# A change to a kernel

A Trainium2 kernel in raw Bass. Each change is traced through the code before it is run; then its result is given, and at the end why.

## The kernel

This version passes the check below. Parts that the changes do not touch are left out, as marked.

~~~python
import concourse.bass as bass
from concourse import mybir
from contextlib import ExitStack
F32 = mybir.dt.float32
F32R = mybir.dt.float32r
F16 = mybir.dt.float16
I32 = mybir.dt.int32
U32 = mybir.dt.uint32
U16 = mybir.dt.uint16
ALU = mybir.AluOpType
ACT = mybir.ActivationFunctionType
AX = mybir.AxisListType
EPS = 1e-5
ROUND = 12582912.0
RSQRT_MAGIC = 1597463007
class Steps:
    def __init__(self, engine, semaphore):
        self.engine, self.semaphore, self.count, self.turns = engine, semaphore, 0, None
    def did(self, instruction):
        instruction.then_inc(self.semaphore, 1)
        self.count += 1
    def join(self):
        self.engine.wait_ge(self.semaphore, self.count if self.turns is None else self.turns + self.count)
    def enter(self, index, first, per_turn):
        self.turns, self.start, self.per_turn = (index - first) * per_turn, self.count, per_turn
    def leave(self, trips):
        assert self.count - self.start == self.per_turn, (self.count, self.start)
        self.turns, self.count = None, self.start + self.per_turn * trips
def gps_layer(nc, x, src, dst, edge_weight1, mW1, mb1, ln_g, ln_b, mW2, mb2, uW1, ub1, uW2, ub2,
              Wqkv, Wout, bout, gamma, beta, Wr, br, W1, b1, W2, b2, out):
    N, D = x.shape
    E = src.shape[0]
    NP = 125
    NB = N // NP
    EC = E // NP
    KD = D // 128
    G = 2
    UE = 128 * G
    TURN = 10
    UNITS = -(-((E + NB * (UE - 1)) // UE) // TURN) * TURN
    TILES = UNITS * G
    SC = 20
    HD = 64
    NQ = Wqkv.shape[0] // 3
    HEADS = NQ // HD
    QC = NQ // 128
    NE, _, HID = W1.shape
    HC = HID // 128
    TOPK = 2
    SLOT_TILES = (TOPK * N + NE * 127) // 128
    KT = TOPK * NB
    HR = NP + 2
    assert NP * NB == N and NP * EC == E and SLOT_TILES % 2 == 0 and D == 256
    dst_table = nc.dram_tensor("dst_table", [N, D], F32).ap()
    sorted_edges = nc.dram_tensor("sorted_edges", [128 * TILES, 4], F32).ap()
    expert_in = nc.dram_tensor("expert_in", [SLOT_TILES * 128, D], F32).ap()
    expert_out = nc.dram_tensor("expert_out", [SLOT_TILES * 128, D], F32).ap()
    ctx = ExitStack()
    with ctx:
        def sem(name):
            return ctx.enter_context(nc.semaphore(name))
        base = (nc.sbuf_base + 31) // 32 * 32
        place, size_of, filled, cursor = {}, {}, {}, [base]
        def region(name, size):
            place[name], size_of[name], filled[name] = cursor[0], size, 0
            cursor[0] += (size + 31) // 32 * 32
        def at(name, shape, dt, owner, byte=0):
            return nc.alloc_sbuf_tensor_at(name, shape, dt, offset=place[owner] + byte)
        def nbytes(shape, dt):
            n = {F16: 2, U16: 2}.get(dt, 4)
            for k in shape[1:]:
                n *= k
            return (n + 31) // 32 * 32
        def inside(name, shape, dt, owner):
            t = at(name, shape, dt, owner, filled[owner])
            filled[owner] += nbytes(shape, dt)
            assert filled[owner] <= size_of[owner], (owner, name, filled[owner])
            return t
        NODE = NB * D * 4
        region("res", NODE)
        region("blocks", NODE)
        assert KD * 128 == D
        region("turned", NODE)
        region("src_hi", NODE)
        region("src_lo", NODE)
        region("edges", TILES * 16 + 512)
        region("work", 34 * 1024)
        region("weights", 32 * 1024)
        region("small", 9600)
        ctx.enter_context(nc.sbuf_tensor("arena", [128, (cursor[0] - base) // 4], F32))
# ... lines 91 to 93 left out
        xnT = at("xnT_t", [128, NB, KD, 128], F32, "turned")
        src_hi = at("src_hi_t", [128, NB, D], F32R, "src_hi")
        src_lo = at("src_lo_t", [128, NB, D], F32R, "src_lo")
        recs = at("recs_t", [128, TILES, 4], F32, "edges")
        rec_sb = at("rec_sb_t", [128, EC, 4], F32, "edges")
        place_u = at("place_u_t", [128, EC], U16, "edges", EC * 16)
        assert 128 * TILES < 65536
        onehot = at("onehot_t", [128, NB, EC], F16, "turned")
        masked = at("masked_t", [128, NB, EC], U16, "turned")
        scanned = at("scanned_t", [128, NB * EC], F16, "work")
        src_i = at("src_i_t", [128, EC], I32, "blocks")
        dst_i = at("dst_i_t", [128, EC], I32, "blocks", 2048)
        blk_f = at("blk_f_t", [128, EC], F32, "blocks", 4096)
        row_f = at("row_f_t", [128, EC], F32, "blocks", 6144)
        rank_f = at("rank_f_t", [128, EC], F32, "blocks", 8192)
        pos_i = at("pos_i_t", [128, EC], I32, "blocks", 10240)
        blk_h = at("blk_h_t", [128, EC], F16, "blocks", 22528)
        low_i = at("low_i_t", [128, EC], I32, "blocks", 12288)
        top_i = at("top_i_t", [128, EC], I32, "blocks", 14336)
        d2_r = at("d2_r_t", [128, EC], F32R, "blocks", 16384)
        d2_f = at("d2_f_t", [128, EC], F32, "blocks", 18432)
        unit_le = at("unit_le_t", [1, UNITS, NB], F16, "work")
        defaults = at("defaults_t", [128, TILES // 10, 4], F32, "blocks", 23552)
        bias_bc = at("bias_bc_t", [128, D], F32, "work", 32768)
        bout_bc = at("bout_bc_t", [128, D], F32, "work", 33792)
# ... lines 119 to 129 left out
        SPLIT = (KD * G - 1) * 128
# ... lines 131 to 137 left out
        x2T = [at(f"x2T{i}", [128, KD, NP], F32, "work", NODE + 1024 * i) for i in range(2)]
        assert 8192 + 4096 * 2 <= NODE
        w1_sb = at("w1_sb_t", [128, NE, KD, HID], F32, "src_hi")
        b1_bc = at("b1_bc_t", [128, NE, HID], F32, "src_hi", 32768)
# ... lines 142 to 171 left out
        iota = s("iota", [128, 256])
        earlier = s("earlier", [128, 128])
        ones = s("ones", [128, 128])
# ... lines 175 to 188 left out
        stats = s("stats", [128, NB, 6])
        meanvar = s("meanvar", [128, NB, 2])
        rstd = s("rstd", [128, NB])
        rowcnt = s("rowcnt", [128, NB])
        cum = s("cum", [128, NB])
        ints = at("ints", [128, NB], I32, "blocks", 24704)
        prefix = s("prefix", [128, NB])
# ... lines 196 to 204 left out
        scat_idx = s("scat_idx", [128, 2, SC], I32)
# ... lines 206 to 239 left out
        scat_rec = inside("scat_rec", [128, 2, SC, 4], F32, "small")
        ps = ctx.enter_context(nc.psum_tensor("ps", [128, 8, 512], F32))
        def bank(b, n=512, rows=128, first=0):
            return ps[0:rows, b, first:first + n]
        edges_in, x_in, mw1_in, bw_in = sem("edges_in"), sem("x_in"), sem("mw1_in"), sem("bw_in")
        wmix_in, small_in, upd_w_in, uw1_in = sem("wmix_in"), sem("small_in"), sem("upd_w_in"), sem("uw1_in")
        defaults_out, zeros_out, recs_in = sem("defaults_out"), sem("zeros_out"), sem("recs_in")
        consts, fills, ident_ok = sem("consts"), sem("fills"), sem("ident_ok")
        dve_step, act_step, pool_step = sem("dve_step"), sem("act_step"), sem("pool_step")
        wT_ps, wT_sb = sem("wT_ps"), sem("wT_sb")
        rowcnt_ok, counts_ps, pos_ok, units_ok = sem("rowcnt_ok"), sem("counts_ps"), sem("pos_ok"), sem("units_ok")
        scattered = [sem(f"scattered{h}") for h in range(2)]
# ... lines 252 to 274 left out
        slot_out = [sem(f"slot_out{k}") for k in range(2)]
        sxT_ps, sxT_sb, sh_ps, sh_pre, sh_sb, shT_ps, shT_lead, shT_sb, sy_ps, sy_sb = (sem(n) for n in (
            "sxT_ps", "sxT_sb", "sh_ps", "sh_pre", "sh_sb", "shT_ps", "shT_lead", "shT_sb", "sy_ps", "sy_sb"))
        pick_in = [sem(f"pick_in{k}") for k in range(4)]
        w2_lead_ok, w2_rest_ok = sem("w2_lead_ok"), sem("w2_rest_ok")
        picked, final_ok, stored = sem("picked"), sem("final_ok"), sem("stored")
        N_CONST, N_FILL = 4, 2
        N_DST = [(NB + 1) // 2, NB // 2]
        SMALL = 9
        CH = [list(range(t, min(t + 4, NB))) for t in range(0, NB, 4)]
        LAST = UNITS + 9
        def here(m, count):
            return not isinstance(m, int) or 0 <= m < count
        def steps(engine, body, first, last, trips_lo, trips_hi, turn):
            for n in range(first, turn * trips_lo):
                body(n, n % turn)
            with engine.Fori(trips_lo, trips_hi) as i:
                for k in range(turn):
                    body(turn * i + k, k)
            for n in range(turn * trips_hi, last):
                body(n, n % turn)
        def after(engine, semaphore, count):
            if not isinstance(count, int) or count > 0:
                engine.wait_ge(semaphore, count)
        def registers(engine, table, first, count, largest):
            _, values = nc.values_load_multi_w_load_instructions(
                table[0:1, bass.ds(first, count)], engines=[engine], min_val=0, max_val=largest,
                skip_runtime_bounds_check_because="the table is written with a minimum against its largest index")
            return values
        def load_blocks(engine, blk, first, k, count):
            if isinstance(first, int):
                skip = max(0, -first)
                first, k, count = first + skip, k + skip, min(count - skip, UNITS - first - skip)
                if count <= 0:
                    return
            blk.update(zip(range(k, k + count), registers(engine, unit_blk, first, count, NB - 1)))
        def load_experts(engine, ex, n, k):
            if k == 0:
                for name, first in (("wide", n), ("late", n - 2)):
                    if isinstance(n, int):
                        low, high = max(first, 0), min(first + 4, SLOT_TILES)
                    else:
                        low, high = first, first + 4
                    if isinstance(n, int) and high <= low:
                        continue
                    count = high - low if isinstance(n, int) else 4
                    skip = low - first if isinstance(n, int) else 0
                    for j, v in enumerate(registers(engine, tile_e, low, count, NE - 1)):
                        ex[name, skip + j] = v
        block = ctx.enter_context(nc.Block())
        @block.sync
        def _(sp):
            sp.dma_start(src_i[0:NP, :], src.rearrange("(p c) -> p c", p=NP)).then_inc(edges_in, 16)
            sp.dma_start(dst_i[0:NP, :], dst.rearrange("(p c) -> p c", p=NP)).then_inc(edges_in, 16)
            sp.dma_start(d2_f[0:NP, :], edge_weight1.rearrange("(p c) a -> p (c a)", p=NP)).then_inc(edges_in, 16)
            sp.dma_start(wkv_nat[:], Wqkv[NQ:3 * NQ, :].rearrange("(q p) c -> p q c", p=128)).then_inc(wmix_in, 16)
            sp.dma_start(wout_nat[:], Wout.rearrange("(o p) f -> p o f", p=128)).then_inc(wmix_in, 16)
            sp.dma_start(wq_nat[:], Wqkv[0:NQ, :].rearrange("(q p) c -> p q c", p=128)).then_inc(wmix_in, 16)
            sp.dma_start(res[0:NP], x.rearrange("(p t) d -> p t d", p=NP)).then_inc(x_in, 16)
            for k in range(KD):
                sp.dma_start(mw1_sb[:, k], mW1[0:2 * D, :].rearrange("(a k p) n -> k p a n", a=2, p=128)[k])\
                  .then_inc(mw1_in, 16)
            sp.dma_start(bw[0:1, :], mb1.rearrange("(a n) -> a n", a=1)).then_inc(bw_in, 16)
            sp.dma_start(bw[1:2, :], mW1[2 * D:2 * D + 1, :]).then_inc(bw_in, 16)
            sp.dma_start(w2c_raw[:], mW2.rearrange("(k p) n -> p k n", p=128)).then_inc(small_in, 16)
            with nc.allow_non_contiguous_dma("vectors of 256 values, one value a partition"):
                for t, v in ((g_col, ln_g), (b_col, ln_b), (ub1_col, ub1), (gamma_col, gamma), (beta_col, beta)):
                    sp.dma_start(t[:], v.rearrange("(k p) -> p k", p=128)).then_inc(small_in, 16)
                sp.dma_start(mb2_bc[:], mb2.partition_broadcast(128)).then_inc(small_in, 16)
                sp.dma_start(wr_sb[:], Wr.rearrange("(k p) e -> p k e", p=128)).then_inc(small_in, 16)
                sp.dma_start(br_bc[:], br.partition_broadcast(128)).then_inc(small_in, 16)
            sp.dma_start(bias_bc[:], ub2.partition_broadcast(128)).then_inc(upd_w_in, 16)
            sp.dma_start(bout_bc[:], bout.partition_broadcast(128)).then_inc(upd_w_in, 16)
            sp.dma_start(uw2_sb[:], uW2.rearrange("(k p) n -> p k n", p=128)).then_inc(upd_w_in, 16)
            sp.wait_ge(fills, N_FILL)
            reps = 10
            sp.dma_start(sorted_edges.rearrange("(p a b) f -> p a (b f)", p=128, a=reps),
                         defaults[:].rearrange("p b f -> p (b f)").unsqueeze(1)
                         .broadcast_to([128, reps, TILES // 10 * 4])).then_inc(defaults_out, 16)
            reps = SLOT_TILES * D // 2048
            sp.dma_start(expert_in.rearrange("(p s) d -> p (s d)", p=128).rearrange("p (a b) -> p a b", a=reps),
                         zero_rows[:].unsqueeze(1).broadcast_to([128, reps, 2048])).then_inc(zeros_out, 16)
            for t in range(NB):
                sp.wait_ge(dst_sb, t + 1)
                sp.dma_start(dst_table.rearrange("(p t) d -> p t d", p=NP)[:, t, :], dst_stage[t % 2][0:NP, :])\
                  .then_inc(dst_out[t % 2], 16)
            sp.wait_ge(mixG_sb, KD)
            sp.dma_start(uw1_sb[:], uW1.rearrange("(k p) n -> p k n", p=128)).then_inc(uw1_in, 16)
            for h in range(2):
                sp.wait_ge(scattered[h], 16 * EC // 2)
            sp.dma_start(recs[:], sorted_edges.rearrange("(p t) f -> p t f", p=128)).then_inc(recs_in, 16)
            sp.wait_ge(pre_ps, UNITS)
            for e in range(NE):
                sp.dma_start(w1_sb[:, e], W1[e].rearrange("(k p) h -> p k h", p=128)).then_inc(w1_in, 16)
            sp.dma_start(b1_bc[:].rearrange("p e h -> p (e h)"),
                         b1.rearrange("e h -> (e h)").partition_broadcast(128)).then_inc(w1_in, 16)
            sp.wait_ge(x2_ok, NB)
            for e in range(NE):
                sp.dma_start(w2_sb[:, e], W2[e].rearrange("(k p) n -> p k n", p=128)).then_inc(w2_in, 16)
            sp.dma_start(b2_bc[:].rearrange("p e n -> p (e n)"),
                         b2.rearrange("e n -> (e n)").partition_broadcast(128)).then_inc(w2_in, 16)
            sp.wait_ge(sent, 16 * KT)
            def slots_step(n, k):
                after(sp, sxT_ps, n - 3)
                sp.dma_start(slot_x[k][:], expert_in[bass.ts(n, 128), :]).then_inc(slot_in[k], 16)
            steps(sp, slots_step, 0, SLOT_TILES, 1, SLOT_TILES // 4, 4)
            for g in range(5):
                sp.wait_ge(final_ok, 5 * (g + 1))
                sp.dma_start(out.rearrange("(p t) d -> p t d", p=NP)[:, 5 * g:5 * g + 5, :],
                             res[0:NP, 5 * g:5 * g + 5, :]).then_inc(stored, 16)
            sp.wait_ge(stored, 16 * 5)
        @block.gpsimd
        def _(pool):
            st = Steps(pool, pool_step)
            st.did(pool.iota(iota[:], [[1, 256]], channel_multiplier=0, allow_small_or_imprecise_dtypes=True))
            st.did(pool.memset(ident[:], 0.0))
            st.did(pool.memset(ones[:], 1.0))
            st.did(pool.memset(eps_col[:], EPS))
            st.did(pool.memset(defaults[:], 0.0))
            st.join()
            pool.affine_select(out=ident[:], in_=ident[:], compare_op=ALU.not_equal, fill=1.0, base=0,
                               pattern=[[-1, 128]], channel_multiplier=1).then_inc(consts, 1)
            pool.affine_select(out=earlier[:], in_=ones[:], compare_op=ALU.is_gt, fill=0.0, base=0,
                               pattern=[[1, 128]], channel_multiplier=-1).then_inc(consts, 1)
            st.did(pool.affine_select(out=bw_sel[:], in_=ones[0:2, :], compare_op=ALU.is_ge, fill=0.0, base=0,
                                      pattern=[[1, 128]], channel_multiplier=-NP))
            pool.memset(defaults[:, :, 1:2], -1.0).then_inc(fills, 1)
            pool.memset(zero_rows[:], 0.0).then_inc(fills, 1)
            st.join()
            pool.affine_select(out=bw_sel[:], in_=bw_sel[:], compare_op=ALU.is_ge, fill=0.0, base=NP - 1,
                               pattern=[[-1, 128]], channel_multiplier=NP).then_inc(consts, 1)
            pool.memset(eps2_col[:], EPS * EPS).then_inc(consts, 1)
            pool.wait_ge(pos_ok, 1)
            pool.wait_ge(defaults_out, 16)
            def carry_wait(k):
                st.did(pool.tensor_tensor(fence[:, k:k + 1], eps_col[0:1, :], eps_col[0:1, :], ALU.add))
            def scatter_group(i):
                for h in range(2):
                    after(pool, scattered[h], i * 16 * SC)
                    st.did(pool.tensor_copy(scat_idx[0:NP, h, :], place_u[0:NP, bass.ds(SC * (2 * i + h), SC)]))
                    st.did(pool.tensor_copy(scat_rec[0:NP, h], rec_sb[0:NP, bass.ds(SC * (2 * i + h), SC), :]))
                    st.join()
                    carry_wait(h)
                    for c in range(SC):
                        pool.indirect_dma_start(
                            out=sorted_edges, out_offset=bass.IndirectOffsetOnAxis(scat_idx[0:NP, h, c:c + 1], 0),
                            in_=scat_rec[0:NP, h, c, :], in_offset=None).then_inc(scattered[h], 16)
            scatter_group(0)
            pool.wait_ge(pos_ok, 2)
            with pool.Fori(1, EC // (2 * SC)) as i:
                st.enter(i, 1, 6)
                scatter_group(i)
            st.leave(EC // (2 * SC) - 1)
            pool.wait_ge(recs_in, 16)
            pool.wait_ge(mixG_sb, KD)
            for i in range(2):
                pool.wait_ge(dst_out[i], 16 * N_DST[i])
            HALF = TURN // 2
            LATER = 3
            def edge_weights(m, k):
                if here(m, UNITS):
                    after(pool, sum_ps, m - TURN + 1)
                    pool.tensor_tensor(hot[:, k, :, NP:HR], recs[:, bass.ds(G * m, G), 2:4],
                                       ones[:, 0:G * 2].rearrange("p (a b) -> p a b", a=G), ALU.mult)\
                        .then_inc(hot_weight, 1)
            def edge_group(i):
                for k in range(TURN):
                    half = k // HALF
                    if k % HALF == 0:
                        for q in range(k, k + HALF):
                            after(pool, row_in[q], 32 * i)
                        st.did(pool.tensor_copy(stage_idx[:, half, :],
                                                recs[:, bass.ds(G * (TURN * i + k), TURN), 0]))
                        st.join()
                    after(pool, msg1n_sb, TURN * (i - 1) + k + 1)
# ... lines 450 to 468 left out
            for k in range(TOPK):
                for t in range(NB):
                    pool.indirect_dma_start(
                        out=expert_in, out_offset=bass.IndirectOffsetOnAxis(slot_i[0:NP, k, t:t + 1], 0),
                        in_=xm[0:NP, t, :], in_offset=None).then_inc(sent, 16)
            def slots_step(n, k):
                pool.wait_ge(sy_sb, n + 1)
                pool.dma_start(expert_out[bass.ts(n, 128), :], slot_y[k % 2][:]).then_inc(slot_out[k % 2], 16)
            steps(pool, slots_step, 0, SLOT_TILES, 1, SLOT_TILES // 4, 4)
            for i in range(2):
                pool.wait_ge(slot_out[i], 16 * SLOT_TILES // 2)
            for t in range(NB):
                if t >= 4:
                    pool.wait_ge(picked, t - 3)
                for k in range(TOPK):
                    pool.indirect_dma_start(
                        out=pick[t % 4][0:NP, k, :], out_offset=None, in_=expert_out,
                        in_offset=bass.IndirectOffsetOnAxis(slot_i[0:NP, k, t:t + 1], 0))\
                        .then_inc(pick_in[t % 4], 16)
        @block.tensor
        def _(pe):
            def turn(out_, in_, rows):
                return pe.transpose(out_, in_, ident[0:rows, 0:rows])
            pe.wait_ge(consts, N_CONST)
            pe.wait_ge(wmix_in, 48)
            for c in range(KD):
                for q in range(2 * QC):
                    m = turn(bank(4 - 2 * c + q // 4, 128, first=q % 4 * 128), wkv_nat[:, q, c * 128:c * 128 + 128], 128)
                m.then_inc(wT_ps, 1)
            for j in range(QC):
                for o in range(KD):
                    m = turn(bank(j // 2, 128, first=j % 2 * D + o * 128), wout_nat[:, o, j * 128:j * 128 + 128], 128)
            m.then_inc(wT_ps, 1)
            pe.wait_ge(rowcnt_ok, 1)
            pe.matmul(bank(6, NB), earlier[0:NP, :], rowcnt[0:NP, :], start=True, stop=True)
            pe.matmul(bank(6, NB, first=32), ones[0:NP, :], rowcnt[0:NP, :], start=True, stop=True).then_inc(counts_ps, 1)
            pe.wait_ge(wrg_ok, 1)
            for k in range(KD):
                pe.matmul(bank(7, NE, first=256), ones[:], wrc[:, k, :], start=(k == 0), stop=(k == KD - 1))
            for k in range(KD):
                m = pe.matmul(bank(7, NE, first=288), beta_bc[:, k, :], wr_sb[:, k, :], start=(k == 0), stop=(k == KD - 1))
            for k in range(KD):
# ... lines 511 to 516 left out
            def turn_xn(t):
                pe.wait_ge(xn_ok, t + 1)
                if t >= 2:
                    pe.wait_ge(xnT_sb, t - 1)
                for k in range(KD):
                    m = turn(bank(t % 2, NP, first=k * NP), xn[0:NP, t, k * 128:k * 128 + 128], NP)
                m.then_inc(xnT_ps, 1)
            def tables(t):
# ... lines 525 to 528 left out
                for a in range(2):
                    o = bank(2 + 2 * a + t % 2, D)
                    for k in range(KD):
                        m = pe.matmul(o, xnT[:, t, k, :], mw1_sb[:, k, a, :], start=(k == 0),
                                      stop=(a == 1 and k == KD - 1))
                    if a == 0:
                        pe.matmul(o, bw_sel[:], bw[:], start=False, stop=True)
# ... lines 536 to 543 left out
            def dots(t):
                pe.wait_ge(kn_ok, t + 1)
                pe.wait_ge(v_sb, t + 1)
                for j in range(QC):
                    m = pe.matmul(bank(6, 128, first=128 * j), v_n[t % 2][0:NP, j * 128:j * 128 + 128],
                                  k_n[t % 2][0:NP, j * 128:j * 128 + 128], start=(t == 0 and j == 0), stop=(t == NB - 1),
                                  skip_group_check=True)
                m.then_inc(dots_ps, 1)
# ... lines 552 to 664 left out
            def turn_sums(c):
                if c >= 1:
                    pe.wait_ge(aggT_sb, c)
                for k in range(KD):
                    for i, t in enumerate(CH[c]):
                        m = turn(bank(k, NP, first=i * NP), agg[0:NP, t, k * 128:k * 128 + 128], NP)
                m.then_inc(aggT_ps, 1)
            def hidden(c):
                pe.wait_ge(aggT_sb, c + 1)
                if c >= 1:
                    pe.wait_ge(hid_pre, c)
                for f in range(KD):
                    for k in range(KD):
                        m = pe.matmul(bank(2 + f, len(CH[c]) * NP), uw1_sb[:, KD + k, f * 128:f * 128 + 128],
                                      aggT[c % 2][:, k, 0:len(CH[c]), :], start=(k == 0), stop=(k == KD - 1))
                m.then_inc(hid_ps, 1)
            def turn_x2(t):
                pe.wait_ge(x2_ok, t + 1)
                if t >= 1:
                    pe.wait_ge(x2T_sb, t)
                for k in range(KD):
                    m = turn(bank(6, NP, first=k * NP), res[0:NP, t, k * 128:k * 128 + 128], NP)
                m.then_inc(x2T_ps, 1)
            def route(t):
                pe.wait_ge(x2T_sb, t + 1)
                for k in range(KD):
                    m = pe.matmul(bank(7, NE, rows=NP, first=t * NE), x2T[t % 2][:, k, :], wrc[:, k, :],
                                  start=(k == 0), stop=(k == KD - 1))
                m.then_inc(logit_ps, 1)
# ... lines 694 to 716 left out
            pe.matmul(bank(3, NE * KT, rows=NP), earlier[0:NP, 0:NP], flat, start=True, stop=True)
            pe.matmul(bank(4, NE * KT, rows=NP), ones[0:NP, 0:NP], flat, start=True, stop=True).then_inc(route_ps, 1)
            pe.wait_ge(w1_in, 16 * (NE + 1))
            pe.wait_ge(w2_rest_ok, NE)
# ... lines 721 to 762 left out
        def stage_dst(act, t):
            act.wait_ge(tab_ps, t + 1)
            if t >= 2:
                act.wait_ge(dst_out[t % 2], 16 * (t // 2))
            act.activation(dst_stage[t % 2][0:NP, :], bank(4 + t % 2, D, rows=NP), ACT.Copy).then_inc(dst_sb, 1)
        @block.scalar
        def _(act):
            A = act.activation
# ... lines 771 to 775 left out
            A(woutT[:].rearrange("p j n -> p (j n)"), ps[:, 0:2, :].rearrange("p a n -> p (a n)"), ACT.Copy)\
                .then_inc(wT_sb, 1)
            act.wait_ge(consts, N_CONST)
            act.wait_ge(var_ok, 1)
            A(rstd[0:NP], meanvar[0:NP, :, 1], ACT.Sqrt, bias=eps_col[0:NP, :]).then_inc(sd_ok, 1)
# ... lines 781 to 852 left out
            def copy_sums(c):
                act.wait_ge(aggT_ps, c + 1)
                if c >= 2:
                    act.wait_ge(hid_ps, c - 1)
                A(aggT[c % 2][:, :, 0:len(CH[c]), :].rearrange("p k i n -> p k (i n)"), ps[:, 0:2, 0:len(CH[c]) * NP],
                  ACT.Copy).then_inc(aggT_sb, 1)
            def copy_x2(t):
                act.wait_ge(x2T_ps, t + 1)
                if t >= 2:
                    act.wait_ge(logit_ps, t - 1)
                A(x2T[t % 2][:].rearrange("p k n -> p (k n)"), bank(6, KD * NP), ACT.Copy).then_inc(x2T_sb, 1)
# ... lines 864 to 885 left out
            def slots_step(n, k):
                m_ = n + 1
                if here(m_, SLOT_TILES):
                    act.wait_ge(sxT_ps, m_ + 1)
                    after(act, sh_ps, m_ - 1)
# ... lines 891 to 894 left out
                m_ = n - 1
                if here(m_, SLOT_TILES):
                    act.wait_ge(shT_ps, m_ + 1)
                    after(act, sy_ps, m_ - 1)
                    A(slot_hT[(k + 1) % 2][:].rearrange("p c n -> p (c n)"), bank(3 + (k + 1) % 2), ACT.Copy)\
                        .then_inc(shT_lead, 1)
                if here(n, SLOT_TILES):
                    act.wait_ge(sh_pre, n + 1)
                    A(slot_h[k % 2][:], slot_h[k % 2][:], ACT.Gelu).then_inc(sh_sb, 1)
            steps(act, slots_step, -1, SLOT_TILES + 1, 1, SLOT_TILES // 4 - 1, 4)
        @block.vector
        def _(dve):
            st = Steps(dve, dve_step)
            def step(ins):
                st.did(ins)
                st.join()
            R = slice(0, NP)
            dve.wait_ge(edges_in, 48)
            dve.wait_ge(consts, N_CONST)
            step(dve.tensor_copy(rank_f[R], src_i[R]))
            step(dve.tensor_scalar(row_f[R], rank_f[R], 1.0 / NB, 0.5 / NB - 0.5, ALU.mult, ALU.add))
            step(dve.tensor_scalar(row_f[R], row_f[R], ROUND, None, ALU.add))
            step(dve.tensor_scalar(row_f[R], row_f[R], -ROUND, None, ALU.add))
            step(dve.scalar_tensor_tensor(blk_f[R], row_f[R], -float(NB), rank_f[R], ALU.mult, ALU.add))
            step(dve.tensor_copy(blk_h[R], blk_f[R]))
            for b in range(NB):
                st.did(dve.tensor_scalar(onehot[R, b, :], blk_h[R], float(b), None, ALU.is_equal))
            st.join()
            flat = onehot[R].rearrange("p b c -> p (b c)")
            step(dve.tensor_tensor_scan(scanned[R], flat, flat, 0.0, ALU.add, ALU.bypass))
            last = scanned[R].rearrange("p (b c) -> p b c", b=NB)[:, :, EC - 1]
            step(dve.tensor_copy(cum[R], last))
            step(dve.tensor_copy(rowcnt[R, 0:1], cum[R, 0:1]))
            st.did(dve.tensor_tensor(rowcnt[R, 1:NB], cum[R, 1:NB], cum[R, 0:NB - 1], ALU.subtract))
            st.join()
            step(dve.tensor_tensor(cum[R], cum[R], rowcnt[R], ALU.subtract))
            dve.tensor_copy(stats[R, 0, 0:1], cum[R, 0:1]).then_inc(rowcnt_ok, 1)
            step(dve.tensor_copy(rec_sb[R, :, 0], dst_i[R]))
            step(dve.tensor_copy(rec_sb[R, :, 1], row_f[R]))
            step(dve.tensor_copy(d2_r[R], d2_f[R]))
            step(dve.tensor_copy(rec_sb[R, :, 2], d2_r[R].bitcast(F32)))
            step(dve.tensor_tensor(rec_sb[R, :, 3], d2_f[R], d2_r[R].bitcast(F32), ALU.subtract))
            dve.wait_ge(counts_ps, 1)
            step(dve.tensor_copy(prefix[:], bank(6, NB)))
            step(dve.tensor_scalar(ends[:], bank(6, NB, first=32), float(UE - 1), None, ALU.add))
            step(dve.tensor_copy(ints[:], ends[:]))
            step(dve.tensor_scalar(ints[:], ints[:], 8, None, ALU.logical_shift_right))
            step(dve.tensor_copy(nunits[:], ints[:]))
            step(dve.tensor_tensor_scan(ends[:], nunits[:], nunits[:], 0.0, ALU.add, ALU.bypass))
            step(dve.tensor_tensor(nunits[:], ends[:], nunits[:], ALU.subtract))
            step(dve.scalar_tensor_tensor(prefix[:], nunits[:], float(UE), prefix[:], ALU.mult, ALU.add))
            step(dve.scalar_tensor_tensor(prefix[R], prefix[R], -1.0, cum[R], ALU.add, ALU.subtract))
            for first, end in ((0, 2 * SC), (2 * SC, EC)):
                C = slice(first, end)
                for b in range(NB):
                    st.did(dve.scalar_tensor_tensor(masked[R, b, C], scanned[R, b * EC + first:b * EC + end],
                                                    prefix[R, b:b + 1], onehot[R, b, C], ALU.add, ALU.mult))
                st.join()
                step(dve.tensor_reduce(rank_f[R, C], masked[R, :, C].rearrange("p b c -> p c b"), AX.X, ALU.add))
                step(dve.tensor_copy(pos_i[R, C], rank_f[R, C]))
                step(dve.tensor_scalar(low_i[R, C], pos_i[R, C], 127, None, ALU.bitwise_and))
                step(dve.tensor_scalar(top_i[R, C], pos_i[R, C], 7, None, ALU.logical_shift_right))
                step(dve.tensor_copy(rank_f[R, C], low_i[R, C]))
                step(dve.tensor_copy(blk_f[R, C], top_i[R, C]))
                step(dve.scalar_tensor_tensor(rank_f[R, C], rank_f[R, C], float(TILES), blk_f[R, C],
                                              ALU.mult, ALU.add))
                dve.tensor_copy(place_u[R, C], rank_f[R, C]).then_inc(pos_ok, 1)
            step(dve.tensor_tensor(unit_le[:], ends[0:1].unsqueeze(1).broadcast_to([1, UNITS, NB]),
                                   iota[0:1, 0:UNITS].unsqueeze(2).broadcast_to([1, UNITS, NB]), ALU.is_le))
            step(dve.tensor_reduce(unit_f[:], unit_le[:], AX.X, ALU.add))
            step(dve.tensor_scalar(unit_f[:], unit_f[:], float(NB - 1), None, ALU.min))
            step(dve.tensor_copy(unit_blk[:], unit_f[:]))
            step(dve.tensor_copy(unit_f[:], unit_blk[:]))
            dve.memset(nw_t[:], 1.0).then_inc(units_ok, 1)
            dve.wait_ge(small_in, 16 * SMALL)
            for k in range(KD):
                st.did(dve.tensor_scalar(w2c[:, k, :], w2c_raw[:, k, :], g_col[:, k:k + 1], None, ALU.mult))
            step(dve.tensor_tensor(b_col[:], b_col[:], g_col[:], ALU.subtract))
            for k in range(KD):
                st.did(dve.tensor_scalar(lb_bc[:, k, :], ones[:], b_col[:, k:k + 1], None, ALU.mult))
            for k in range(KD):
                st.did(dve.tensor_scalar(wrc[:, k, :], wr_sb[:, k, :], gamma_col[:, k:k + 1], None, ALU.mult))
                st.did(dve.tensor_scalar(beta_bc[:, k, :], ones[:], beta_col[:, k:k + 1], None, ALU.mult))
            st.join()
            dve.memset(nw_t[:], 0.0).then_inc(wrg_ok, 1)
            dve.wait_ge(router_ps, 1)
            step(dve.tensor_tensor(shift[:], bank(7, D), mb2_bc[:], ALU.add))
            for k in range(KD):
                st.did(dve.scalar_tensor_tensor(w2c[:, k, :], shift[:], 1.0 / D, w2c[:, k, :], ALU.mult, ALU.add))
            step(dve.tensor_scalar(cum[:, 0:NE], bank(7, NE, first=256), -1.0 / D, None, ALU.mult))
            for k in range(KD):
                st.did(dve.tensor_tensor(wrc[:, k, :], wrc[:, k, :], cum[:, 0:NE], ALU.add))
            st.did(dve.tensor_tensor(logit0[:], bank(7, NE, first=288), br_bc[:], ALU.add))
            st.join()
# ... lines 989 to 992 left out
            def block_stats(t):
                step(dve.bn_stats(stats[R, t, :], res[R, t, :]))
                st.did(dve.bn_aggr(meanvar[R, t, :], stats[R, t, :]))
# ... lines 996 to 1005 left out
            for t in range(NB):
                dve.tensor_scalar(xn[R, t, :], res[R, t, :], meanvar[R, t, 0:1], rstd[R, t:t + 1],
                                  ALU.subtract, ALU.mult).then_inc(xn_ok, 1)
            dve.wait_ge(zeros_out, 16)
            for t in range(NB):
# ... lines 1011 to 1018 left out
            dve.tensor_tensor(heads, heads, wmean[:].unsqueeze(2).broadcast_to([128, KD * 2 * HEADS, HD]),
                              ALU.subtract).then_inc(wkv_centered, 1)
            dve.wait_ge(upd_w_in, 48)
            step(dve.tensor_tensor(bias_bc[:], bias_bc[:], bout_bc[:], ALU.add))
            for t in range(NB):
# ... lines 1024 to 1035 left out
                dve.tensor_tensor(k_n[t % 2][R].rearrange("p (h d) -> p h d", d=HD),
                                  ps[R, b, :].rearrange("p (h d) -> p h d", d=HD),
                                  kv_rs[R].unsqueeze(2).broadcast_to([NP, HEADS, HD]), ALU.mult).then_inc(kn_ok, 1)
                st.did(dve.tensor_tensor(res[R, t, :], res[R, t, :], xn[R, t, :], ALU.add))
            dve.wait_ge(dots_ps, NB)
# ... lines 1041 to 1052 left out
            def rstd_step(q, s, pair_exists):
# ... lines 1054 to 1069 left out
                elif q == 13:
                    dve.tensor_scalar(nw_b[:, s:s + 2, :], nw_b[:, s:s + 2, :], 1.0, None, ALU.add).then_inc(rstd_ok, 1)
                    return
                elif part == 0:
# ... lines 1074 to 1079 left out
            def edge_step(n, k, turn_rows):
# ... lines 1081 to 1086 left out
                if here(m_, UNITS):
                    after(dve, sum_ps, m_ - TURN + 1)
                    rows = recs[:, bass.ds(G * m_, G), 1:2]
                    dve.tensor_tensor(hot[:, kk, :, 0:NP], iota[:, 0:NP].unsqueeze(1).broadcast_to([128, G, NP]),
                                      rows.broadcast_to([128, G, NP]), ALU.is_equal).then_inc(hot_ready, 1)
                if k % 2:
                    rstd_step(0, slot, pair_on)
# ... lines 1094 to 1137 left out
            dve.tensor_copy(ident_r[:], ident[:]).then_inc(w2_split, 1)
            dve.wait_ge(recs_in, 16)
            for n in range(-1, TURN):
                edge_step(n, n % TURN, 32)
# ... lines 1142 to 1150 left out
            def add_hidden(c):
                blocks = CH[c]
                dve.wait_ge(hid_ps, c + 1)
                if c >= 2:
                    dve.wait_ge(upd_ps, 4 * (c - 1))
                for f in range(KD):
                    m = dve.tensor_tensor(hidT[c % 2][:, f, 0:len(blocks), :],
                                          bank(2 + f, len(blocks) * NP).rearrange("p (i n) -> p i n", n=NP),
                                          xnT[:, blocks[0]:blocks[0] + len(blocks), f, 0:NP], ALU.add)
                    if f == 0:
                        st.did(m)
                m.then_inc(hid_pre, 1)
# ... lines 1163 to 1185 left out
            step(dve.reciprocal(rstd[R], rstd[R]))
            dve.scalar_tensor_tensor(nbias[R], meanvar[R, :, 0], -1.0, rstd[R], ALU.mult, ALU.mult).then_inc(rstd2_ok, 1)
            dve.wait_ge(logit_ps, NB)
            step(dve.tensor_tensor(logits[R], bank(7, NB * NE, rows=NP).rearrange("p (t e) -> p t e", e=NE),
# ... lines 1190 to 1196 left out
            st.join()
            dve.tensor_tensor(wtmp[R], top_v[R, :, 1], top_v[R, :, 0], ALU.subtract).then_inc(gap_ok, 1)
            for k in range(TOPK):
                st.did(dve.tensor_copy(top_f[R, k, :], top_e[R, :, k]))
# ... lines 1201 to 1237 left out
            for e in range(NE):
                dve.wait_ge(w2_lead_ok, e + 1)
                dve.tensor_tensor(w2_rest[:, e], w2_sb[:, e], w2_lead[:, e].bitcast(F32), ALU.subtract).then_inc(w2_rest_ok, 1)
            dve.wait_ge(w1_in, 16 * (NE + 1))
            dve.wait_ge(w2_in, 16 * (NE + 1))
# ... lines 1243 to 1271 left out
            for t in range(NB):
# ... lines 1273 to 1275 left out
                dve.scalar_tensor_tensor(res[R, t, :], pick[t % 4][R, 1, :], wgt[R, 1, t:t + 1], res[R, t, :],
                                         ALU.mult, ALU.add).then_inc(final_ok, 1)
                dve.wait_ge(final_ok, t + 1)
                dve.memset(nw_t[:], 0.0).then_inc(picked, 1)
_INS = ['x', 'src', 'dst', 'edge_weight1', 'L0_gnn_mW1', 'L0_gnn_mb1', 'L0_gnn_ln_g', 'L0_gnn_ln_b', 'L0_gnn_mW2',
# ... lines 1281 to 1283 left out
def kernel(**inputs):
# ... lines 1285 to 1290 left out
    for name in _INS:
        a = _np.ascontiguousarray(inputs[name])
        arrays[f"in_{name}_dram"] = a
        args.append(nc.dram_tensor(f"in_{name}_dram", a.shape, _mybir.dt.from_np(a.dtype), kind="ExternalInput").ap())
    out = nc.dram_tensor("out_0_dram", inputs["x"].shape, _mybir.dt.float32, kind="ExternalOutput").ap()
# ... lines 1296 to 1299 left out
~~~

## The check

Each version is built for the chip and then run in the instruction-level simulator with its race detector on. The run must end, and the outputs must be finite and agree with the reference within bounds. A version can fail by a data race, a semaphore race, a deadlock, NaN or inf, wrong values, a read of memory that it has not written, or a refusal by the build. The simulator fills memory that was never written with NaN and refuses most reads of bytes that still belong to an earlier tile.

## Change 1, to the kernel above

~~~diff
--- before.py
+++ after.py
@@ -32,14 +32,15 @@
     E = src.shape[0]
     NP = 125
     NB = N // NP
-    EC = E // NP
+    EC = -(-(-(-E // 128)) // 28) * 28
+    EDGE_PADS = 128 * EC - E
     KD = D // 128
     G = 2
     UE = 128 * G
     TURN = 10
     UNITS = -(-((E + NB * (UE - 1)) // UE) // TURN) * TURN
     TILES = UNITS * G
-    SC = 20
+    SC = 14
     HD = 64
     NQ = Wqkv.shape[0] // 3
     HEADS = NQ // HD
@@ -50,9 +51,9 @@
     SLOT_TILES = (TOPK * N + NE * 127) // 128
     KT = TOPK * NB
     HR = NP + 2
-    assert NP * NB == N and NP * EC == E and SLOT_TILES % 2 == 0 and D == 256
+    assert NP * NB == N and 0 <= EDGE_PADS < EC and EC % (2 * SC) == 0 and SLOT_TILES % 2 == 0 and D == 256
     dst_table = nc.dram_tensor("dst_table", [N, D], F32).ap()
-    sorted_edges = nc.dram_tensor("sorted_edges", [128 * TILES, 4], F32).ap()
+    sorted_edges = nc.dram_tensor("sorted_edges", [128 * TILES + 1, 4], F32).ap()
     expert_in = nc.dram_tensor("expert_in", [SLOT_TILES * 128, D], F32).ap()
     expert_out = nc.dram_tensor("expert_out", [SLOT_TILES * 128, D], F32).ap()
     ctx = ExitStack()
@@ -107,6 +108,7 @@
         row_f = at("row_f_t", [128, EC], F32, "blocks", 6144)
         rank_f = at("rank_f_t", [128, EC], F32, "blocks", 8192)
         pos_i = at("pos_i_t", [128, EC], I32, "blocks", 10240)
+        dump_f = at("dump_f_t", [128, EC], F32, "blocks", 20480)
         blk_h = at("blk_h_t", [128, EC], F16, "blocks", 22528)
         low_i = at("low_i_t", [128, EC], I32, "blocks", 12288)
         top_i = at("top_i_t", [128, EC], I32, "blocks", 14336)
@@ -278,7 +280,7 @@
         pick_in = [sem(f"pick_in{k}") for k in range(4)]
         w2_lead_ok, w2_rest_ok = sem("w2_lead_ok"), sem("w2_rest_ok")
         picked, final_ok, stored = sem("picked"), sem("final_ok"), sem("stored")
-        N_CONST, N_FILL = 4, 2
+        N_CONST, N_FILL = 5, 2
         N_DST = [(NB + 1) // 2, NB // 2]
         SMALL = 9
         CH = [list(range(t, min(t + 4, NB))) for t in range(0, NB, 4)]
@@ -324,9 +326,9 @@
         block = ctx.enter_context(nc.Block())
         @block.sync
         def _(sp):
-            sp.dma_start(src_i[0:NP, :], src.rearrange("(p c) -> p c", p=NP)).then_inc(edges_in, 16)
-            sp.dma_start(dst_i[0:NP, :], dst.rearrange("(p c) -> p c", p=NP)).then_inc(edges_in, 16)
-            sp.dma_start(d2_f[0:NP, :], edge_weight1.rearrange("(p c) a -> p (c a)", p=NP)).then_inc(edges_in, 16)
+            for t, v in ((src_i, src), (dst_i, dst), (d2_f, edge_weight1.rearrange("e a -> (e a)"))):
+                sp.dma_start(t[0:127, :], v[0:127 * EC].rearrange("(p c) -> p c", p=127)).then_inc(edges_in, 16)
+                sp.dma_start(t[127:128, :], v[E - EC:E].rearrange("(p c) -> p c", p=1)).then_inc(edges_in, 16)
             sp.dma_start(wkv_nat[:], Wqkv[NQ:3 * NQ, :].rearrange("(q p) c -> p q c", p=128)).then_inc(wmix_in, 16)
             sp.dma_start(wout_nat[:], Wout.rearrange("(o p) f -> p o f", p=128)).then_inc(wmix_in, 16)
             sp.dma_start(wq_nat[:], Wqkv[0:NQ, :].rearrange("(q p) c -> p q c", p=128)).then_inc(wmix_in, 16)
@@ -348,7 +350,7 @@
             sp.dma_start(uw2_sb[:], uW2.rearrange("(k p) n -> p k n", p=128)).then_inc(upd_w_in, 16)
             sp.wait_ge(fills, N_FILL)
             reps = 10
-            sp.dma_start(sorted_edges.rearrange("(p a b) f -> p a (b f)", p=128, a=reps),
+            sp.dma_start(sorted_edges[0:128 * TILES].rearrange("(p a b) f -> p a (b f)", p=128, a=reps),
                          defaults[:].rearrange("p b f -> p (b f)").unsqueeze(1)
                          .broadcast_to([128, reps, TILES // 10 * 4])).then_inc(defaults_out, 16)
             reps = SLOT_TILES * D // 2048
@@ -361,8 +363,8 @@
             sp.wait_ge(mixG_sb, KD)
             sp.dma_start(uw1_sb[:], uW1.rearrange("(k p) n -> p k n", p=128)).then_inc(uw1_in, 16)
             for h in range(2):
-                sp.wait_ge(scattered[h], 16 * EC // 2)
-            sp.dma_start(recs[:], sorted_edges.rearrange("(p t) f -> p t f", p=128)).then_inc(recs_in, 16)
+                sp.wait_ge(scattered[h], 16 * (EC // 2))
+            sp.dma_start(recs[:], sorted_edges[0:128 * TILES].rearrange("(p t) f -> p t f", p=128)).then_inc(recs_in, 16)
             sp.wait_ge(pre_ps, UNITS)
             for e in range(NE):
                 sp.dma_start(w1_sb[:, e], W1[e].rearrange("(k p) h -> p k h", p=128)).then_inc(w1_in, 16)
@@ -390,10 +392,14 @@
             st.did(pool.memset(ident[:], 0.0))
             st.did(pool.memset(ones[:], 1.0))
             st.did(pool.memset(eps_col[:], EPS))
+            st.did(pool.memset(dump_f[:], 0.0))
             st.did(pool.memset(defaults[:], 0.0))
             st.join()
             pool.affine_select(out=ident[:], in_=ident[:], compare_op=ALU.not_equal, fill=1.0, base=0,
                                pattern=[[-1, 128]], channel_multiplier=1).then_inc(consts, 1)
+            pool.affine_select(out=dump_f[:], in_=dump_f[:], compare_op=ALU.is_ge, fill=float(128 * TILES),
+                               base=127 * 1024 - EDGE_PADS, pattern=[[1, EC]], channel_multiplier=-1024)\
+                .then_inc(consts, 1)
             pool.affine_select(out=earlier[:], in_=ones[:], compare_op=ALU.is_gt, fill=0.0, base=0,
                                pattern=[[1, 128]], channel_multiplier=-1).then_inc(consts, 1)
             st.did(pool.affine_select(out=bw_sel[:], in_=ones[0:2, :], compare_op=ALU.is_ge, fill=0.0, base=0,
@@ -411,14 +417,14 @@
             def scatter_group(i):
                 for h in range(2):
                     after(pool, scattered[h], i * 16 * SC)
-                    st.did(pool.tensor_copy(scat_idx[0:NP, h, :], place_u[0:NP, bass.ds(SC * (2 * i + h), SC)]))
-                    st.did(pool.tensor_copy(scat_rec[0:NP, h], rec_sb[0:NP, bass.ds(SC * (2 * i + h), SC), :]))
+                    st.did(pool.tensor_copy(scat_idx[:, h, :], place_u[:, bass.ds(SC * (2 * i + h), SC)]))
+                    st.did(pool.tensor_copy(scat_rec[:, h], rec_sb[:, bass.ds(SC * (2 * i + h), SC), :]))
                     st.join()
                     carry_wait(h)
                     for c in range(SC):
                         pool.indirect_dma_start(
-                            out=sorted_edges, out_offset=bass.IndirectOffsetOnAxis(scat_idx[0:NP, h, c:c + 1], 0),
-                            in_=scat_rec[0:NP, h, c, :], in_offset=None).then_inc(scattered[h], 16)
+                            out=sorted_edges, out_offset=bass.IndirectOffsetOnAxis(scat_idx[:, h, c:c + 1], 0),
+                            in_=scat_rec[:, h, c, :], in_offset=None).then_inc(scattered[h], 16)
             scatter_group(0)
             pool.wait_ge(pos_ok, 2)
             with pool.Fori(1, EC // (2 * SC)) as i:
@@ -500,8 +506,8 @@
                     m = turn(bank(j // 2, 128, first=j % 2 * D + o * 128), wout_nat[:, o, j * 128:j * 128 + 128], 128)
             m.then_inc(wT_ps, 1)
             pe.wait_ge(rowcnt_ok, 1)
-            pe.matmul(bank(6, NB), earlier[0:NP, :], rowcnt[0:NP, :], start=True, stop=True)
-            pe.matmul(bank(6, NB, first=32), ones[0:NP, :], rowcnt[0:NP, :], start=True, stop=True).then_inc(counts_ps, 1)
+            pe.matmul(bank(6, NB), earlier[:], rowcnt[:], start=True, stop=True)
+            pe.matmul(bank(6, NB, first=32), ones[:], rowcnt[:], start=True, stop=True).then_inc(counts_ps, 1)
             pe.wait_ge(wrg_ok, 1)
             for k in range(KD):
                 pe.matmul(bank(7, NE, first=256), ones[:], wrc[:, k, :], start=(k == 0), stop=(k == KD - 1))
@@ -909,31 +915,31 @@
                 st.did(ins)
                 st.join()
             R = slice(0, NP)
-            dve.wait_ge(edges_in, 48)
+            dve.wait_ge(edges_in, 96)
             dve.wait_ge(consts, N_CONST)
-            step(dve.tensor_copy(rank_f[R], src_i[R]))
-            step(dve.tensor_scalar(row_f[R], rank_f[R], 1.0 / NB, 0.5 / NB - 0.5, ALU.mult, ALU.add))
-            step(dve.tensor_scalar(row_f[R], row_f[R], ROUND, None, ALU.add))
-            step(dve.tensor_scalar(row_f[R], row_f[R], -ROUND, None, ALU.add))
-            step(dve.scalar_tensor_tensor(blk_f[R], row_f[R], -float(NB), rank_f[R], ALU.mult, ALU.add))
-            step(dve.tensor_copy(blk_h[R], blk_f[R]))
+            step(dve.tensor_copy(rank_f[:], src_i[:]))
+            step(dve.tensor_scalar(row_f[:], rank_f[:], 1.0 / NB, 0.5 / NB - 0.5, ALU.mult, ALU.add))
+            step(dve.tensor_scalar(row_f[:], row_f[:], ROUND, None, ALU.add))
+            step(dve.tensor_scalar(row_f[:], row_f[:], -ROUND, None, ALU.add))
+            step(dve.scalar_tensor_tensor(blk_f[:], row_f[:], -float(NB), rank_f[:], ALU.mult, ALU.add))
+            step(dve.tensor_tensor(blk_h[:], blk_f[:], dump_f[:], ALU.add))
             for b in range(NB):
-                st.did(dve.tensor_scalar(onehot[R, b, :], blk_h[R], float(b), None, ALU.is_equal))
+                st.did(dve.tensor_scalar(onehot[:, b, :], blk_h[:], float(b), None, ALU.is_equal))
             st.join()
-            flat = onehot[R].rearrange("p b c -> p (b c)")
-            step(dve.tensor_tensor_scan(scanned[R], flat, flat, 0.0, ALU.add, ALU.bypass))
-            last = scanned[R].rearrange("p (b c) -> p b c", b=NB)[:, :, EC - 1]
-            step(dve.tensor_copy(cum[R], last))
-            step(dve.tensor_copy(rowcnt[R, 0:1], cum[R, 0:1]))
-            st.did(dve.tensor_tensor(rowcnt[R, 1:NB], cum[R, 1:NB], cum[R, 0:NB - 1], ALU.subtract))
+            flat = onehot[:].rearrange("p b c -> p (b c)")
+            step(dve.tensor_tensor_scan(scanned[:], flat, flat, 0.0, ALU.add, ALU.bypass))
+            last = scanned[:].rearrange("p (b c) -> p b c", b=NB)[:, :, EC - 1]
+            step(dve.tensor_copy(cum[:], last))
+            step(dve.tensor_copy(rowcnt[:, 0:1], cum[:, 0:1]))
+            st.did(dve.tensor_tensor(rowcnt[:, 1:NB], cum[:, 1:NB], cum[:, 0:NB - 1], ALU.subtract))
             st.join()
-            step(dve.tensor_tensor(cum[R], cum[R], rowcnt[R], ALU.subtract))
-            dve.tensor_copy(stats[R, 0, 0:1], cum[R, 0:1]).then_inc(rowcnt_ok, 1)
-            step(dve.tensor_copy(rec_sb[R, :, 0], dst_i[R]))
-            step(dve.tensor_copy(rec_sb[R, :, 1], row_f[R]))
-            step(dve.tensor_copy(d2_r[R], d2_f[R]))
-            step(dve.tensor_copy(rec_sb[R, :, 2], d2_r[R].bitcast(F32)))
-            step(dve.tensor_tensor(rec_sb[R, :, 3], d2_f[R], d2_r[R].bitcast(F32), ALU.subtract))
+            step(dve.tensor_tensor(cum[:], cum[:], rowcnt[:], ALU.subtract))
+            dve.tensor_copy(stats[:, 0, 0:1], cum[:, 0:1]).then_inc(rowcnt_ok, 1)
+            step(dve.tensor_copy(rec_sb[:, :, 0], dst_i[:]))
+            step(dve.tensor_copy(rec_sb[:, :, 1], row_f[:]))
+            step(dve.tensor_copy(d2_r[:], d2_f[:]))
+            step(dve.tensor_copy(rec_sb[:, :, 2], d2_r[:].bitcast(F32)))
+            step(dve.tensor_tensor(rec_sb[:, :, 3], d2_f[:], d2_r[:].bitcast(F32), ALU.subtract))
             dve.wait_ge(counts_ps, 1)
             step(dve.tensor_copy(prefix[:], bank(6, NB)))
             step(dve.tensor_scalar(ends[:], bank(6, NB, first=32), float(UE - 1), None, ALU.add))
@@ -943,22 +949,22 @@
             step(dve.tensor_tensor_scan(ends[:], nunits[:], nunits[:], 0.0, ALU.add, ALU.bypass))
             step(dve.tensor_tensor(nunits[:], ends[:], nunits[:], ALU.subtract))
             step(dve.scalar_tensor_tensor(prefix[:], nunits[:], float(UE), prefix[:], ALU.mult, ALU.add))
-            step(dve.scalar_tensor_tensor(prefix[R], prefix[R], -1.0, cum[R], ALU.add, ALU.subtract))
+            step(dve.scalar_tensor_tensor(prefix[:], prefix[:], -1.0, cum[:], ALU.add, ALU.subtract))
             for first, end in ((0, 2 * SC), (2 * SC, EC)):
                 C = slice(first, end)
                 for b in range(NB):
-                    st.did(dve.scalar_tensor_tensor(masked[R, b, C], scanned[R, b * EC + first:b * EC + end],
-                                                    prefix[R, b:b + 1], onehot[R, b, C], ALU.add, ALU.mult))
+                    st.did(dve.scalar_tensor_tensor(masked[:, b, C], scanned[:, b * EC + first:b * EC + end],
+                                                    prefix[:, b:b + 1], onehot[:, b, C], ALU.add, ALU.mult))
                 st.join()
-                step(dve.tensor_reduce(rank_f[R, C], masked[R, :, C].rearrange("p b c -> p c b"), AX.X, ALU.add))
-                step(dve.tensor_copy(pos_i[R, C], rank_f[R, C]))
-                step(dve.tensor_scalar(low_i[R, C], pos_i[R, C], 127, None, ALU.bitwise_and))
-                step(dve.tensor_scalar(top_i[R, C], pos_i[R, C], 7, None, ALU.logical_shift_right))
-                step(dve.tensor_copy(rank_f[R, C], low_i[R, C]))
-                step(dve.tensor_copy(blk_f[R, C], top_i[R, C]))
-                step(dve.scalar_tensor_tensor(rank_f[R, C], rank_f[R, C], float(TILES), blk_f[R, C],
+                step(dve.tensor_reduce(rank_f[:, C], masked[:, :, C].rearrange("p b c -> p c b"), AX.X, ALU.add))
+                step(dve.tensor_copy(pos_i[:, C], rank_f[:, C]))
+                step(dve.tensor_scalar(low_i[:, C], pos_i[:, C], 127, None, ALU.bitwise_and))
+                step(dve.tensor_scalar(top_i[:, C], pos_i[:, C], 7, None, ALU.logical_shift_right))
+                step(dve.tensor_copy(rank_f[:, C], low_i[:, C]))
+                step(dve.tensor_copy(blk_f[:, C], top_i[:, C]))
+                step(dve.scalar_tensor_tensor(rank_f[:, C], rank_f[:, C], float(TILES), blk_f[:, C],
                                               ALU.mult, ALU.add))
-                dve.tensor_copy(place_u[R, C], rank_f[R, C]).then_inc(pos_ok, 1)
+                dve.tensor_tensor(place_u[:, C], rank_f[:, C], dump_f[:, C], ALU.add).then_inc(pos_ok, 1)
             step(dve.tensor_tensor(unit_le[:], ends[0:1].unsqueeze(1).broadcast_to([1, UNITS, NB]),
                                    iota[0:1, 0:UNITS].unsqueeze(2).broadcast_to([1, UNITS, NB]), ALU.is_le))
             step(dve.tensor_reduce(unit_f[:], unit_le[:], AX.X, ALU.add))
~~~

### Trace

1. The diff, in order.
- Sizes: `EC` becomes a padded multiple of 28, `EDGE_PADS` is new, and `SC` goes from 20 to 14. The assert changes and `sorted_edges` gains one row.
- `dump_f` is new, in region `blocks` at byte 20480. `N_CONST` goes from 4 to 5.
- sync: six edge loads replace three. The defaults store and the `recs` load are sliced to `128 * TILES` rows, and the `scattered` wait is bracketed.
- gpsimd: a memset and an `affine_select` of `dump_f`; the scatter uses 128 partitions.
- tensor: the two count matmuls contract 128 rows.
- vector: `edges_in` wait of 96, all sorting on 128 partitions, and `dump_f` added into `blk_h` and `place_u`.

2. Shapes. The final loop stores five groups of five blocks, which fits NB = 25 and N = 3125. E is not printed. The old 2048-byte slots allow EC up to 512, and E = 50000 (old EC 400, a multiple of 40) is taken as the working case. Then ceil(50000/128) = 391, so EC = 392 and EDGE_PADS = 50176 - 50000 = 176. The assert holds: 176 < 392 and 392 % 28 = 0. UNITS = 230, TILES = 460 and 128 * TILES = 58880.

3. Does `dump_f` overlap a live buffer in `blocks`? `d2_f` ends at 18432 + 1568 = 20000. `dump_f` spans 20480 to 22048, `blk_h` 22528 to 23312, `defaults` 23552 to 24288, and `ints` starts at 24704. No printed neighbour overlaps. In `edges`, `rec_sb` takes 6272 bytes and `place_u` ends at 7056, inside 7872. `scanned` and `onehot` take 19600 bytes, less than the former 20000. Some buffer declarations are left out and are not judged.

4. Edge loads. Partitions 0 to 126 take edges 0 to 49783. Partition 127 takes `v[E - EC:E]`, edges 49608 to 49999. Its first 176 columns therefore repeat edges of partition 126. Six loads add 96, matching `dve.wait_ge(edges_in, 96)`; only the full total is waited on, so partial DMA increments cannot release it early.

5. Are exactly those repeats marked? The `affine_select` value is 127 * 1024 - 176 + c - 1024p. At p = 127 it is c - 176: columns 0 to 175 are negative and take the fill 58880, and column 176 keeps 0. At p = 126 it is 848 + c, always kept. The in-place read follows the memset through `st.join()`. The mask is exact.

6. Constants count: ident, dump_f, earlier, final bw_sel and eps2_col each increment `consts`, five in all. All are on Pool and every printed waiter wants all five through `N_CONST`. DVE reads of `dump_f` come after that wait. No deadlock here.

7. Does 58880 break fp16 in `blk_h`? The fp16 maximum is 65504 and the spacing there is 32, so 58880 plus a block up to 24 stays finite and equals no b below 25. The one-hot is zero for a pad. `scanned` counts at most 392 per partition, exact in fp16. All 128 partitions of `cum`, `rowcnt`, `rec_sb` and `scanned` are written before they are read, partition 127 included.

8. Counts on PE: `earlier[:]` and `ones[:]` are full [128, 128], and `rowcnt[:]` has 128 written rows before `rowcnt_ok`. The output is still bank 6, columns 0 to 24 and 32 to 56. Pads add nothing, so the total is 50000 and UNITS still suffices. `prefix[:]` then covers partition 127.

9. Positions. For a pad every `masked` value is (finite) * 0 = 0, so `rank_f` is 0 and `place_u` is 58880, below 65536. For a real edge `dump_f` is 0 and the old permutation is unchanged. Row 58880 exists because of the extra row, so it is not out of bounds. The `recs` load stops before it, so its contents never reach a result. The defaults store writes 128 * 10 * 46 = 58880 rows, exactly its slice.

10. Scatter loop. `scatter_group(0)` uses columns 0 to 13 and 14 to 27, which the first pos slice of 2 * SC = 28 covers. The second increment covers 28 to 391. `Fori(1, 14)` runs 13 trips. At i = 7, columns 196 to 223 are used after `scattered[h]` reaches 7 * 16 * 14 = 1568. The last trip, i = 13, ends at column 391. Each turn makes 2 * (2 copies + 1 fence) = 6 steps, matching `st.enter(i, 1, 6)`. Each semaphore ends at 14 * 14 * 16 = 3136, and sync waits for 16 * 196 = 3136. The joined copies feed the DMAs and the count before each reuse guards `scat_idx` and `scat_rec`.

11. Can the repeated target row race? Columns 0 to 175 of partition 127 all scatter to row 58880, in separate DMAs with no wait between those of one half-group. The Trainium skill's DMA page says that two DMAs through the same engine are not ordered, so these are genuinely unordered writes to the same 16 bytes. Within one DMA the index is unique, since only one partition carries it. On the chip the effect is confined to which record remains in row 58880, which nothing reads. Whether the detector resolves indirect writes to rows is not settled by the printed code. The passing version already leaves many indirect writes to `sorted_edges` in flight, but its rows are distinct, so it does not settle the point. This remains an open risk of a data race.

12. Late reuse. `recs` overwrites `rec_sb` and `place_u` only after all scatters landed, hence after Pool's copies. Later DVE use of `blocks` follows the `dump_f` reads in DVE order, many joins later. `stats[:, 0, 0:1]` writes three more partitions that the printed per-block code does not read. `edge_group`, `edge_step` and `tables` are partly left out; the printed parts still receive the same records.

13. Weighing. Arithmetic, counts, spaces and initialization close. The riskiest new access is the scatter to row 58880: its bounds close by `[128 * TILES + 1, 4]` and its values by the read slice `sorted_edges[0:128 * TILES]`, while its write order stays open. A race report on that unread row is the main alternative; a pass is the likelier forecast.

Verdict before the run: it passes the check (chance of passing: 69 in 100).

### Result

The version failed with a data race.

~~~text
RaceCondition: Single-core race (core 0)
WRITE(sorted_edges) without proper synchronization with prior op WRITE(sorted_edges) that updates scattered0 to 16, but this WRITE only waited on scattered0 >= 0. Both are SDMA packets (numbered per (queue, engine) ring, over the whole run, in the order their producers registered them): prior is packet #0 on SWDGE queue 0 (qPoolDynamic) engine 15; current is packet #1 on SWDGE queue 0 (qPoolDynamic) engine 15: same ring (engine 15), but no packet from #0 up to (not including) #1 carries DMB or WB, and a bit on the later packet itself orders nothing before it. Remedy: DMB or WB on the earlier p [cut]
Prior Instruction I-414 :  PL DMACopy out=[dt.float32@sorted_edges_set:[[4, 56321], [1, 4]]] in=[dt.float32@scat_rec_207_set:[[112, 128], [1, 4]], dt.int32@scat_idx_174_set:[[28, 128], [1, 1]], R[Pool_last_index_412]] queue=qPoolDynamic mode=Copy oob_is_err=True cce_op=AluOpType.bypass single_packet=False ant_dge_precooked=False  update:S[scattered0]+=16
Current Instruction I-417 :  PL DMACopy out=[dt.float32@sorted_edges_set:[[4, 56321], [1, 4]]] in=[dt.float32@scat_rec_207_set+4:[[112, 128], [1, 4]], dt.int32@scat_idx_174_set+1:[[28, 128], [1, 1]], R[Pool_last_index_415]] queue=qPoolDynamic mode=Copy oob_is_err=True cce_op=AluOpType.bypass single_packet=False ant_dge_precooked=False  update:S[scattered0]+=16
~~~

## Trying a fix

Step 11 names it: I-414 and I-417 scatter columns 0 and 1 of partition 127, both to row 56320 of the 56321-row `sorted_edges`. UNITS is 220, not 230. Each of the 176 pads needs its own row; serial waits would needlessly restructure the loop.

~~~diff
--- before.py
+++ after.py
@@ -54,5 +54,5 @@
     assert NP * NB == N and 0 <= EDGE_PADS < EC and EC % (2 * SC) == 0 and SLOT_TILES % 2 == 0 and D == 256
     dst_table = nc.dram_tensor("dst_table", [N, D], F32).ap()
-    sorted_edges = nc.dram_tensor("sorted_edges", [128 * TILES + 1, 4], F32).ap()
+    sorted_edges = nc.dram_tensor("sorted_edges", [128 * TILES + EDGE_PADS, 4], F32).ap()
     expert_in = nc.dram_tensor("expert_in", [SLOT_TILES * 128, D], F32).ap()
     expert_out = nc.dram_tensor("expert_out", [SLOT_TILES * 128, D], F32).ap()
@@ -99,5 +99,5 @@
         rec_sb = at("rec_sb_t", [128, EC, 4], F32, "edges")
         place_u = at("place_u_t", [128, EC], U16, "edges", EC * 16)
-        assert 128 * TILES < 65536
+        assert 128 * TILES + EDGE_PADS < 65536 and EDGE_PADS <= 256
         onehot = at("onehot_t", [128, NB, EC], F16, "turned")
         masked = at("masked_t", [128, NB, EC], U16, "turned")
@@ -398,5 +398,5 @@
             pool.affine_select(out=ident[:], in_=ident[:], compare_op=ALU.not_equal, fill=1.0, base=0,
                                pattern=[[-1, 128]], channel_multiplier=1).then_inc(consts, 1)
-            pool.affine_select(out=dump_f[:], in_=dump_f[:], compare_op=ALU.is_ge, fill=float(128 * TILES),
+            pool.affine_select(out=dump_f[:], in_=dump_f[:], compare_op=ALU.is_ge, fill=1.0,
                                base=127 * 1024 - EDGE_PADS, pattern=[[1, EC]], channel_multiplier=-1024)\
                 .then_inc(consts, 1)
@@ -918,4 +918,6 @@
             dve.wait_ge(edges_in, 96)
             dve.wait_ge(consts, N_CONST)
+            step(dve.scalar_tensor_tensor(dump_f[:, 0:EDGE_PADS], iota[:, 0:EDGE_PADS], float(128 * TILES),
+                                          dump_f[:, 0:EDGE_PADS], ALU.add, ALU.mult))
             step(dve.tensor_copy(rank_f[:], src_i[:]))
             step(dve.tensor_scalar(row_f[:], rank_f[:], 1.0 / NB, 0.5 / NB - 0.5, ALU.mult, ALU.add))
~~~

Pad column c now targets row 56320 + c, distinct up to 56495 and inside 56496 rows; real edges still add zero. The fp16 values remain finite and match no block. The new DVE step follows `consts`, which follows the joined `iota`, and is joined before use. The last pad row fits U16. Left-out users of `blocks`, or dependence on 125 partitions, are the remaining risk, so passing is likely. Chance of passing: 84 in 100.

The patched version passed the check.

The run confirms that distinct pad rows clear the check; it was not run on a chip. This cures the fault: the colliding writes are gone, with no wait added between the scatters; the one new wait is the join of the new DVE step. "Each of the 176 pads needs its own row" overstates. `after(pool, scattered[h], i * 16 * SC)` orders groups of one half, so 28 rows would do. The new assert gives up sizes with more than 256 pads.

## Why change 1 failed

The deciding rule is on the Trainium skill's DMA page: two DMAs through the same engine are not ordered, and only the full completion semaphore orders them. Before the change, distinct rows protected the scatter inside each half-group, whose DMAs have no wait between them.

Only the checker objects: on a chip the order decides just what stays in row 56320, and the printed `recs` load reads `sorted_edges[0:128 * TILES]` (not run).

The trace in hindsight. Step 11 reached the colliding writes and then left them open: "Whether the detector resolves indirect writes to rows is not settled by the printed code." Step 13 let the unread row outweigh them. The check names any data race as a failure, whether or not the bytes are read, so distinctness was the property to keep, and the change drops it. The patched version restores it and passes.

Step 2 also miscounts. With its assumed E = 50000 and NB = 25, `(E + NB * (UE - 1)) // UE` is 56375 // 256 = 220, already a multiple of 10, so TILES is 440 and `128 * TILES` is 56320. The 230, 460 and 58880 of step 2, and the 58880 of steps 5, 7, 9, 11 and 13, are wrong; step 3's `defaults` ends at 24256 and its `edges` region has 7552 bytes; step 9's 46 should be 44. The space and fp16 conclusions survive.

To carry over. When padding is sent to a dump row by several indirect DMAs with no wait between them, check that each DMA's pad gets its own row: an unread destination still counts as a race under this check.
